# A change to a kernel

A Trainium2 kernel in raw Bass. Each change is traced through the code before it is run; then its result is given, and at the end why.

## The inputs

From the reference program:

~~~python
kernel_name = 'mk_dlrm_tower_d1_rec_r8_2fca9b'
~~~

The reference program's inputs, by name, type and shape:

~~~text
dense_ctx: float32 [512, 16]
ids: int32 [512, 32]
tbl_0: float32 [12500, 256]
tbl_1: float32 [1000, 256]
tbl_2: float32 [1000, 256]
tbl_3: float32 [1250, 256]
tbl_4: float32 [12500, 256]
tbl_5: float32 [12500, 256]
tbl_6: float32 [12500, 256]
tbl_7: float32 [1000, 256]
tbl_8: float32 [12500, 256]
tbl_9: float32 [1000, 256]
tbl_10: float32 [1250, 256]
tbl_11: float32 [1250, 256]
tbl_12: float32 [1000, 256]
tbl_13: float32 [1250, 256]
tbl_14: float32 [1000, 256]
tbl_15: float32 [1000, 256]
tbl_16: float32 [12500, 256]
tbl_17: float32 [1250, 256]
tbl_18: float32 [12500, 256]
tbl_19: float32 [1250, 256]
tbl_20: float32 [12500, 256]
tbl_21: float32 [1250, 256]
tbl_22: float32 [1250, 256]
tbl_23: float32 [1000, 256]
tbl_24: float32 [1000, 256]
tbl_25: float32 [1250, 256]
tbl_26: float32 [1250, 256]
tbl_27: float32 [1250, 256]
tbl_28: float32 [1250, 256]
tbl_29: float32 [1250, 256]
tbl_30: float32 [1000, 256]
tbl_31: float32 [1000, 256]
W_top1: float32 [512, 512]
b_top1: float32 [512]
W_top2: float32 [512, 256]
b_top2: float32 [256]
W_top3: float32 [256, 1]
~~~

## The kernel

This version passes the check below.

~~~python
from contextlib import ExitStack
import concourse.bass as bass
from concourse import mybir
F32 = mybir.dt.float32
I32 = mybir.dt.int32
ALU = mybir.AluOpType
ACT = mybir.ActivationFunctionType
P = 128
FIELDS = 32
QUADS = P // FIELDS
BATCH = 512
DIM = 256
CHUNKS = DIM // P
GROUPS = BATCH // QUADS
STEP = 16
PAIRS = STEP // 2
HALF = STEP // 2
STEPS = GROUPS // STEP
BLOCK_STEPS = 2
BLOCK = BLOCK_STEPS * STEP * QUADS
BLOCKS = BATCH // BLOCK
SLOTS = FIELDS // QUADS
H1 = 512
H2 = 256
N1 = H1 // P
N2 = H2 // P
DENSE = 16
def tower_kernel(nc, ids, tables, dense, w1, w2, vectors, y):
    with ExitStack() as ctx:
        def sb(name, shape, dt=F32):
            return ctx.enter_context(nc.sbuf_tensor(name, shape, dt))
        def psum(name, shape):
            return ctx.enter_context(nc.psum_tensor(name, shape, F32))
        def sem(name):
            return ctx.enter_context(nc.semaphore(name))
        ids_sb = sb("ids_sb", [P, GROUPS + 1], I32)
        idx = sb("idx", [P, GROUPS], I32)
        ident = sb("ident", [P, P])
        rows = sb("rows", [P, STEP, DIM])
        xt = sb("xt", [P, 2, 2, DIM])
        z = sb("z", [P, SLOTS, BATCH])
        w1_sb = sb("w1_sb", [P, SLOTS, H1])
        w2_sb = sb("w2_sb", [P, N1, H2])
        vec_sb = sb("vec_sb", [P, N1 + 2 * N2])
        h1 = sb("h1", [P, N1, BLOCK])
        h2 = sb("h2", [P, N2, BLOCK])
        y_row = sb("y_row", [1, BATCH])
        b1 = vec_sb[:, 0:N1]
        b2 = vec_sb[:, N1:N1 + N2]
        w3 = vec_sb[:, N1 + N2:N1 + 2 * N2]
        xt_ps = psum("xt_ps", [P, 2, 2, DIM])
        gram_ps = psum("gram_ps", [P, 2, HALF, P])
        act_ps = psum("act_ps", [P, 4, BLOCK])
        dve_ps = psum("dve_ps", [P, 2, BLOCK])
        h1_ps = [act_ps[:, 0, :], act_ps[:, 1, :], act_ps[:, 2, :], dve_ps[:, 0, :]]
        h2_ps = [act_ps[:, 3, :], dve_ps[:, 1, :]]
        y_ps = act_ps[0:1, 0, :]
        ids_loaded = sem("ids_loaded")
        dense_loaded = sem("dense_loaded")
        w1_loaded = sem("w1_loaded")
        w2_loaded = sem("w2_loaded")
        vec_loaded = sem("vec_loaded")
        idx_ready = sem("idx_ready")
        ident_zeroed = sem("ident_zeroed")
        ident_ready = sem("ident_ready")
        rows_landed = [sem(f"rows_landed_{n}") for n in range(STEP)]
        transposed = sem("transposed")
        xt_dve = sem("xt_dve")
        xt_act = sem("xt_act")
        gram_done = sem("gram_done")
        z_dve = sem("z_dve")
        z_act = sem("z_act")
        h1_done = sem("h1_done")
        h1_act = sem("h1_act")
        h1_dve = sem("h1_dve")
        h2_done = sem("h2_done")
        h2_act = sem("h2_act")
        h2_dve = sem("h2_dve")
        y_done = sem("y_done")
        y_free = sem("y_free")
        y_stored = sem("y_stored")
        z_by_quad = z[:].rearrange("p s (g q) -> p q g s", q=QUADS)
        def copy_dots(copy, quads, first, slot0, count):
            half, at = slot0 // HALF, slot0 % HALF
            for q in quads:
                for jq in range(QUADS):
                    lo = 1 if jq == 0 else 0
                    j0 = FIELDS * q + SLOTS * jq
                    last = copy(
                        z_by_quad[FIELDS * jq:FIELDS * (jq + 1), q, bass.ds(first, count), lo:SLOTS],
                        gram_ps[FIELDS * q:FIELDS * (q + 1), half, at:at + count, j0 + lo:j0 + SLOTS])
            return last
        block = ctx.enter_context(nc.Block())
        @block.sync
        def _(sp):
            sp.dma_start(ids_sb[:], ids).then_inc(ids_loaded, 16)
            sp.wait_ge(transposed, 2)
            sp.dma_start(z[0:FIELDS, 0, :], dense).then_inc(dense_loaded, 16)
            for n in range(SLOTS):
                sp.wait_ge(transposed, n + 3)
                sp.dma_start(w1_sb[:, n, :], w1[:, n, :]).then_inc(w1_loaded, 16)
            sp.wait_ge(transposed, SLOTS + 3)
            sp.dma_start(w2_sb[:], w2.rearrange("(k p) n -> p k n", p=P)).then_inc(w2_loaded, 16)
            sp.wait_ge(y_free, 1 + BLOCKS)
            sp.dma_start(y.rearrange("b o -> o b"), y_row[:]).then_inc(y_stored, 16)
            sp.wait_ge(y_stored, 16)
        @block.gpsimd
        def _(pool):
            nc.gpsimd.memset(ident[:], 0.0).then_inc(ident_zeroed, 1)
            pool.wait_ge(ident_zeroed, 1)
            nc.gpsimd.affine_select(out=ident[:], in_=ident[:], compare_op=ALU.not_equal, fill=1.0,
                                    base=0, pattern=[[-1, P]], channel_multiplier=1).then_inc(ident_ready, 1)
            pool.wait_ge(idx_ready, 1)
            for g in range(GROUPS):
                if g == STEP:
                    pool.wait_ge(idx_ready, 2)
                if g >= STEP:
                    pool.wait_ge(transposed, g - STEP + 1)
                pool.indirect_dma_start(rows[:, g % STEP, :], None, tables,
                                        bass.IndirectOffsetOnAxis(idx[:, g:g + 1], 0)
                                        ).then_inc(rows_landed[g % STEP], 16)
        @block.tensor
        def _(pe):
            def transpose_group(s, n, bank, place):
                pe.wait_ge(rows_landed[n], 16 * (s + 1))
                for k in range(CHUNKS):
                    last = nc.tensor.transpose(xt_ps[:, bank, place, P * k:P * (k + 1)],
                                               rows[:, n, P * k:P * (k + 1)], ident[:])
                last.then_inc(transposed, 1)
            def gram_group(n, bank, place):
                for k in range(CHUNKS):
                    x = xt[:, bank, place, P * k:P * (k + 1)]
                    last = nc.tensor.matmul(gram_ps[:, n // HALF, n % HALF, :], x, x,
                                            start=(k == 0), stop=(k == CHUNKS - 1))
                return last
            def transpose_pair(s, p):
                for place in range(2):
                    transpose_group(s, 2 * p + place, p % 2, place)
            def gram_pair(s, p):
                if p % (HALF // 2) == 0:
                    pe.wait_ge(z_dve, 2 * s + 2 * p // HALF + 1)
                    pe.wait_ge(z_act, 2 * s + 2 * p // HALF + 1)
                pe.wait_ge(xt_act if p % 2 else xt_dve, PAIRS // 2 * s + p // 2 + 1)
                gram_group(2 * p, p % 2, 0)
                gram_group(2 * p + 1, p % 2, 1).then_inc(gram_done, 1)
            def step(s, mlp=None, last=False):
                for p in range(1, PAIRS - last):
                    transpose_pair(s, p)
                    gram_pair(s, p - 1)
                    if mlp and p in mlp:
                        mlp[p]()
                if not last:
                    transpose_pair(s + 1, 0)
                    gram_pair(s, PAIRS - 1)
                    return
                transpose_group(s, STEP - 2, 1, 0)
                gram_pair(s, PAIRS - 2)
                transpose_group(s, STEP - 1, 0, 0)
                pe.wait_ge(xt_act, PAIRS // 2 * (s + 1))
                gram_group(STEP - 2, 1, 0)
                pe.wait_ge(xt_dve, PAIRS // 2 * (s + 1) + 1)
                gram_group(STEP - 1, 0, 0).then_inc(gram_done, 1)
            def h1_part(col, features):
                for m in features:
                    for s in range(SLOTS):
                        last = nc.tensor.matmul(h1_ps[m], w1_sb[:, s, P * m:P * (m + 1)],
                                                z[:, s, bass.ds(col, BLOCK)],
                                                start=(s == 0), stop=(s == SLOTS - 1))
                last.then_inc(h1_done, 1)
            def h2_all(b):
                for m in range(N2):
                    for k in range(N1):
                        if m == 0 and k in (0, N1 - 1):
                            pe.wait_ge(h1_dve if k else h1_act, b + 1)
                        last = nc.tensor.matmul(h2_ps[m], w2_sb[:, k, P * m:P * (m + 1)],
                                                h1[:, k, :], start=(k == 0), stop=(k == N1 - 1))
                    last.then_inc(h2_done, 1)
            def y_all(b):
                for m in range(N2):
                    pe.wait_ge(h2_dve if m else h2_act, b + 1)
                    last = nc.tensor.matmul(y_ps[:, :], w3[:, m:m + 1], h2[:, m, :],
                                            start=(m == 0), stop=(m == N2 - 1))
                last.then_inc(y_done, 1)
            def mlp_stages(b, col, halves):
                def first():
                    pe.wait_ge(z_dve, 2 + halves)
                    pe.wait_ge(z_act, 2 + halves)
                    pe.wait_ge(y_free, b + 1)
                    h1_part(col, range(N1 - 1))
                return {1: first, 2: lambda: h1_part(col, [N1 - 1]),
                        4: lambda: h2_all(b), 5: lambda: y_all(b)}
            pe.wait_ge(ident_ready, 1)
            transpose_pair(0, 0)
            step(0)
            pe.wait_ge(dense_loaded, 16)
            pe.wait_ge(w1_loaded, 16 * SLOTS)
            pe.wait_ge(w2_loaded, 16)
            pe.wait_ge(vec_loaded, 16)
            with pe.Fori(0, BLOCKS - 1) as b:
                step(BLOCK_STEPS * b + 1)
                step(BLOCK_STEPS * b + 2, mlp_stages(b, BLOCK * b, 2 * BLOCK_STEPS * (b + 1)))
            step(STEPS - 1, last=True)
            for _, stage in sorted(mlp_stages(BLOCKS - 1, BATCH - BLOCK, 2 * STEPS).items()):
                stage()
        @block.vector
        def _(dve):
            dve.wait_ge(ids_loaded, 16)
            for lo, hi in ((0, STEP), (STEP, GROUPS)):
                nc.vector.tensor_tensor(idx[:, lo:hi], ids_sb[:, lo:hi],
                                        ids_sb[:, GROUPS:GROUPS + 1].to_broadcast([P, hi - lo]),
                                        ALU.add).then_inc(idx_ready, 1)
            dve.sem_inc(z_dve, 2)
            dve.sem_inc(y_free, 1)
            def copy_pair(s, p):
                dve.wait_ge(transposed, STEP * s + 2 * p + 2)
                nc.vector.tensor_copy(xt[:, 0], xt_ps[:, 0]).then_inc(xt_dve, 1)
            def dots(s, slot0, count):
                dve.wait_ge(gram_done, PAIRS * s + (slot0 + count) // 2)
                return copy_dots(nc.vector.tensor_copy, (0, 1), STEP * s + slot0, slot0, count)
            def step(s, mlp=None, last=False):
                for p in range(2, PAIRS, 2):
                    copy_pair(s, p)
                    if mlp:
                        mlp[p]()
                    if p == PAIRS // 2:
                        dots(s, 0, HALF).then_inc(z_dve, 1)
                if not last:
                    copy_pair(s + 1, 0)
                    dots(s, HALF, HALF).then_inc(z_dve, 1)
                    return
                dots(s, HALF, HALF // 2)
                dve.wait_ge(transposed, STEP * (s + 1))
                nc.vector.tensor_copy(xt[:, 0, 0], xt_ps[:, 0, 0]).then_inc(xt_dve, 1)
                dots(s, HALF + HALF // 2, HALF // 2).then_inc(z_dve, 1)
            def h1_relu(b):
                m = N1 - 1
                dve.wait_ge(h1_done, 2 * b + 2)
                nc.vector.tensor_scalar(h1[:, m, :], h1_ps[m], b1[:, m:m + 1], 0.0,
                                        ALU.add, ALU.max).then_inc(h1_dve, 1)
            def h2_relu(b):
                dve.wait_ge(h2_done, 2 * b + 2)
                nc.vector.tensor_scalar(h2[:, 1, :], h2_ps[1], b2[:, 1:2], 0.0,
                                        ALU.add, ALU.max).then_inc(h2_dve, 1)
            def y_copy(b):
                dve.wait_ge(y_done, b + 1)
                nc.vector.tensor_copy(y_row[:, bass.ts(b, BLOCK)], y_ps).then_inc(y_free, 1)
            def mlp_stages(b):
                return {2: lambda: h1_relu(b), 4: lambda: h2_relu(b), 6: lambda: y_copy(b)}
            copy_pair(0, 0)
            step(0)
            dve.wait_ge(vec_loaded, 16)
            with dve.Fori(0, BLOCKS - 1) as b:
                step(BLOCK_STEPS * b + 1)
                step(BLOCK_STEPS * b + 2, mlp_stages(b))
            step(STEPS - 1, last=True)
            for _, stage in sorted(mlp_stages(BLOCKS - 1).items()):
                stage()
        @block.scalar
        def _(act):
            act.dma_start(vec_sb[:], vectors).then_inc(vec_loaded, 16)
            act.sem_inc(z_act, 2)
            def copy_pair(s, p):
                act.wait_ge(transposed, STEP * s + 2 * p + 2)
                nc.scalar.copy(xt[:, 1], xt_ps[:, 1]).then_inc(xt_act, 1)
            def dots(s, slot0, count):
                act.wait_ge(gram_done, PAIRS * s + (slot0 + count) // 2)
                return copy_dots(nc.scalar.copy, (2, 3), STEP * s + slot0, slot0, count)
            def step(s, mlp=None, last=False):
                for p in range(1, PAIRS - last, 2):
                    copy_pair(s, p)
                    if p == PAIRS // 2 - 1:
                        dots(s, 0, HALF).then_inc(z_act, 1)
                    if mlp and p in mlp:
                        mlp[p]()
                if not last:
                    dots(s, HALF, HALF).then_inc(z_act, 1)
                    return
                dots(s, HALF, HALF // 2)
                act.wait_ge(transposed, STEP * (s + 1) - 1)
                nc.scalar.copy(xt[:, 1, 0], xt_ps[:, 1, 0]).then_inc(xt_act, 1)
                dots(s, HALF + HALF // 2, HALF // 2).then_inc(z_act, 1)
            def h1_relu(b):
                act.wait_ge(h1_done, 2 * b + 1)
                for m in range(N1 - 1):
                    last = nc.scalar.activation(h1[:, m, :], h1_ps[m], ACT.Relu,
                                                bias=b1[:, m:m + 1])
                last.then_inc(h1_act, 1)
            def h2_relu(b):
                act.wait_ge(h2_done, 2 * b + 1)
                nc.scalar.activation(h2[:, 0, :], h2_ps[0], ACT.Relu,
                                     bias=b2[:, 0:1]).then_inc(h2_act, 1)
            def mlp_stages(b):
                return {1: lambda: h1_relu(b), 3: lambda: h2_relu(b)}
            step(0)
            act.wait_ge(vec_loaded, 16)
            with act.Fori(0, BLOCKS - 1) as b:
                step(BLOCK_STEPS * b + 1)
                step(BLOCK_STEPS * b + 2, mlp_stages(b))
            step(STEPS - 1, last=True)
            for _, stage in sorted(mlp_stages(BLOCKS - 1).items()):
                stage()
def interaction_weights(w_top1):
    import numpy as np
    out = np.zeros((QUADS, FIELDS, SLOTS, w_top1.shape[1]), w_top1.dtype)
    i, j = np.triu_indices(FIELDS, k=1)
    out[j // SLOTS, i, j % SLOTS] = w_top1[:len(i)]
    out[0, :DENSE, 0] = w_top1[len(i):]
    return out.reshape(P, SLOTS, -1)
def kernel(**inputs):
    import numpy as np
    import concourse.bacc as bacc
    from concourse.bass_utils import run_bass_kernel_spmd
    a = {name: np.asarray(x) for name, x in inputs.items()}
    tables = [a[f"tbl_{f}"] for f in range(FIELDS)]
    starts = np.cumsum([0] + [len(t) for t in tables[:-1]]).astype(np.int32)
    ids = a["ids"].reshape(GROUPS, QUADS, FIELDS).transpose(1, 2, 0).reshape(P, GROUPS)
    dense = np.zeros((FIELDS, BATCH), a["dense_ctx"].dtype)
    dense[:DENSE] = a["dense_ctx"].T
    arrays = {
        "ids": np.concatenate([ids, np.tile(starts, QUADS).reshape(P, 1)], axis=1),
        "tables": np.concatenate(tables, axis=0),
        "dense": dense,
        "w1": interaction_weights(a["W_top1"]),
        "w2": np.ascontiguousarray(a["W_top2"]),
        "vectors": np.ascontiguousarray(np.concatenate(
            [a[n].reshape(-1, P) for n in ("b_top1", "b_top2", "W_top3")], axis=0).T),
    }
    nc = bacc.Bacc("TRN2", target_bir_lowering=False, num_devices=1)
    args = [nc.dram_tensor(name, x.shape, mybir.dt.from_np(x.dtype), kind="ExternalInput").ap()
            for name, x in arrays.items()]
    y = nc.dram_tensor("y", (BATCH, 1), F32, kind="ExternalOutput").ap()
    tower_kernel(nc, *args, y)
    run = run_bass_kernel_spmd(nc, [arrays], core_ids=[0])
    return run.results[0]["y"]
~~~

## The check

Each version is built for the chip and then run in the instruction-level simulator with its race detector on. The run must end, and the outputs must be finite and agree with the reference within bounds. A version can fail by a data race, a semaphore race, a deadlock, NaN or inf, wrong values, a read of memory that it has not written, or a refusal by the build. The simulator fills memory that was never written with NaN and refuses most reads of bytes that still belong to an earlier tile.

## Change 1, to the kernel above

~~~diff
--- before.py
+++ after.py
@@ -12,13 +12,15 @@
 DIM = 256
 CHUNKS = DIM // P
 GROUPS = BATCH // QUADS
-STEP = 16
-PAIRS = STEP // 2
-HALF = STEP // 2
-STEPS = GROUPS // STEP
-BLOCK_STEPS = 2
-BLOCK = BLOCK_STEPS * STEP * QUADS
-BLOCKS = BATCH // BLOCK
+PAIRS = GROUPS // 2
+RING = 32
+OCTET = 8
+OCTETS = GROUPS // OCTET
+OCTET_PAIRS = OCTET // 2
+OCTET_COLS = OCTET * QUADS
+BLOCK_OCTETS = ((0, 4), (4, 8), (8, 11), (11, 14), (14, 16))
+BLOCKS = len(BLOCK_OCTETS)
+WIDEST = 4 * OCTET_COLS
 SLOTS = FIELDS // QUADS
 H1 = 512
 H2 = 256
@@ -36,25 +38,25 @@
         ids_sb = sb("ids_sb", [P, GROUPS + 1], I32)
         idx = sb("idx", [P, GROUPS], I32)
         ident = sb("ident", [P, P])
-        rows = sb("rows", [P, STEP, DIM])
+        rows = sb("rows", [P, RING, DIM])
         xt = sb("xt", [P, 2, 2, DIM])
         z = sb("z", [P, SLOTS, BATCH])
         w1_sb = sb("w1_sb", [P, SLOTS, H1])
         w2_sb = sb("w2_sb", [P, N1, H2])
         vec_sb = sb("vec_sb", [P, N1 + 2 * N2])
-        h1 = sb("h1", [P, N1, BLOCK])
-        h2 = sb("h2", [P, N2, BLOCK])
+        h1 = sb("h1", [P, N1, WIDEST])
+        h2 = sb("h2", [P, N2, WIDEST])
         y_row = sb("y_row", [1, BATCH])
         b1 = vec_sb[:, 0:N1]
         b2 = vec_sb[:, N1:N1 + N2]
         w3 = vec_sb[:, N1 + N2:N1 + 2 * N2]
         xt_ps = psum("xt_ps", [P, 2, 2, DIM])
-        gram_ps = psum("gram_ps", [P, 2, HALF, P])
-        act_ps = psum("act_ps", [P, 4, BLOCK])
-        dve_ps = psum("dve_ps", [P, 2, BLOCK])
-        h1_ps = [act_ps[:, 0, :], act_ps[:, 1, :], act_ps[:, 2, :], dve_ps[:, 0, :]]
-        h2_ps = [act_ps[:, 3, :], dve_ps[:, 1, :]]
-        y_ps = act_ps[0:1, 0, :]
+        gram_ps = psum("gram_ps", [P, 2, OCTET, P])
+        act_ps = psum("act_ps", [P, 4, WIDEST])
+        dve_ps = psum("dve_ps", [P, 4, WIDEST])
+        h1_ps = [act_ps[:, 0, :], dve_ps[:, 0, :], act_ps[:, 1, :], dve_ps[:, 1, :]]
+        h2_ps = [act_ps[:, 2, :], dve_ps[:, 2, :]]
+        y_ps = act_ps[0:1, 3, :]
         ids_loaded = sem("ids_loaded")
         dense_loaded = sem("dense_loaded")
         w1_loaded = sem("w1_loaded")
@@ -63,7 +65,7 @@
         idx_ready = sem("idx_ready")
         ident_zeroed = sem("ident_zeroed")
         ident_ready = sem("ident_ready")
-        rows_landed = [sem(f"rows_landed_{n}") for n in range(STEP)]
+        rows_landed = [sem(f"rows_landed_{n}") for n in range(RING)]
         transposed = sem("transposed")
         xt_dve = sem("xt_dve")
         xt_act = sem("xt_act")
@@ -77,19 +79,27 @@
         h2_act = sem("h2_act")
         h2_dve = sem("h2_dve")
         y_done = sem("y_done")
-        y_free = sem("y_free")
+        y_copied = sem("y_copied")
         y_stored = sem("y_stored")
         z_by_quad = z[:].rearrange("p s (g q) -> p q g s", q=QUADS)
-        def copy_dots(copy, quads, first, slot0, count):
-            half, at = slot0 // HALF, slot0 % HALF
+        def copy_dots(copy, quads, first, count):
+            o, at = first // OCTET, first % OCTET
             for q in quads:
                 for jq in range(QUADS):
                     lo = 1 if jq == 0 else 0
                     j0 = FIELDS * q + SLOTS * jq
                     last = copy(
-                        z_by_quad[FIELDS * jq:FIELDS * (jq + 1), q, bass.ds(first, count), lo:SLOTS],
-                        gram_ps[FIELDS * q:FIELDS * (q + 1), half, at:at + count, j0 + lo:j0 + SLOTS])
+                        z_by_quad[FIELDS * jq:FIELDS * (jq + 1), q, first:first + count, lo:SLOTS],
+                        gram_ps[FIELDS * q:FIELDS * (q + 1), o % 2, at:at + count, j0 + lo:j0 + SLOTS])
             return last
+        def block_cols(b):
+            lo, hi = BLOCK_OCTETS[b]
+            return OCTET_COLS * lo, OCTET_COLS * (hi - lo)
+        def block_of_pair(stage_pair):
+            for b in range(BLOCKS - 1):
+                if stage_pair == OCTET_PAIRS * BLOCK_OCTETS[b][1] + 1:
+                    return b
+            return None
         block = ctx.enter_context(nc.Block())
         @block.sync
         def _(sp):
@@ -101,7 +111,7 @@
                 sp.dma_start(w1_sb[:, n, :], w1[:, n, :]).then_inc(w1_loaded, 16)
             sp.wait_ge(transposed, SLOTS + 3)
             sp.dma_start(w2_sb[:], w2.rearrange("(k p) n -> p k n", p=P)).then_inc(w2_loaded, 16)
-            sp.wait_ge(y_free, 1 + BLOCKS)
+            sp.wait_ge(y_copied, BLOCKS)
             sp.dma_start(y.rearrange("b o -> o b"), y_row[:]).then_inc(y_stored, 16)
             sp.wait_ge(y_stored, 16)
         @block.gpsimd
@@ -112,193 +122,184 @@
                                     base=0, pattern=[[-1, P]], channel_multiplier=1).then_inc(ident_ready, 1)
             pool.wait_ge(idx_ready, 1)
             for g in range(GROUPS):
-                if g == STEP:
+                if g == OCTET:
                     pool.wait_ge(idx_ready, 2)
-                if g >= STEP:
-                    pool.wait_ge(transposed, g - STEP + 1)
-                pool.indirect_dma_start(rows[:, g % STEP, :], None, tables,
+                if g >= RING:
+                    pool.wait_ge(transposed, g - RING + 1)
+                pool.indirect_dma_start(rows[:, g % RING, :], None, tables,
                                         bass.IndirectOffsetOnAxis(idx[:, g:g + 1], 0)
-                                        ).then_inc(rows_landed[g % STEP], 16)
+                                        ).then_inc(rows_landed[g % RING], 16)
         @block.tensor
         def _(pe):
-            def transpose_group(s, n, bank, place):
-                pe.wait_ge(rows_landed[n], 16 * (s + 1))
+            def transpose_group(g, bank, place):
+                pe.wait_ge(rows_landed[g % RING], 16 * (g // RING + 1))
                 for k in range(CHUNKS):
                     last = nc.tensor.transpose(xt_ps[:, bank, place, P * k:P * (k + 1)],
-                                               rows[:, n, P * k:P * (k + 1)], ident[:])
+                                               rows[:, g % RING, P * k:P * (k + 1)], ident[:])
                 last.then_inc(transposed, 1)
-            def gram_group(n, bank, place):
+            def gram_group(g, bank, place):
                 for k in range(CHUNKS):
                     x = xt[:, bank, place, P * k:P * (k + 1)]
-                    last = nc.tensor.matmul(gram_ps[:, n // HALF, n % HALF, :], x, x,
+                    last = nc.tensor.matmul(gram_ps[:, g // OCTET % 2, g % OCTET, :], x, x,
                                             start=(k == 0), stop=(k == CHUNKS - 1))
                 return last
-            def transpose_pair(s, p):
+            def transpose_pair(pair):
                 for place in range(2):
-                    transpose_group(s, 2 * p + place, p % 2, place)
-            def gram_pair(s, p):
-                if p % (HALF // 2) == 0:
-                    pe.wait_ge(z_dve, 2 * s + 2 * p // HALF + 1)
-                    pe.wait_ge(z_act, 2 * s + 2 * p // HALF + 1)
-                pe.wait_ge(xt_act if p % 2 else xt_dve, PAIRS // 2 * s + p // 2 + 1)
-                gram_group(2 * p, p % 2, 0)
-                gram_group(2 * p + 1, p % 2, 1).then_inc(gram_done, 1)
-            def step(s, mlp=None, last=False):
-                for p in range(1, PAIRS - last):
-                    transpose_pair(s, p)
-                    gram_pair(s, p - 1)
-                    if mlp and p in mlp:
-                        mlp[p]()
-                if not last:
-                    transpose_pair(s + 1, 0)
-                    gram_pair(s, PAIRS - 1)
-                    return
-                transpose_group(s, STEP - 2, 1, 0)
-                gram_pair(s, PAIRS - 2)
-                transpose_group(s, STEP - 1, 0, 0)
-                pe.wait_ge(xt_act, PAIRS // 2 * (s + 1))
-                gram_group(STEP - 2, 1, 0)
-                pe.wait_ge(xt_dve, PAIRS // 2 * (s + 1) + 1)
-                gram_group(STEP - 1, 0, 0).then_inc(gram_done, 1)
-            def h1_part(col, features):
+                    transpose_group(2 * pair + place, pair % 2, place)
+            def gram_pair(pair):
+                octet = pair // OCTET_PAIRS
+                if pair % OCTET_PAIRS == 0 and octet >= 2:
+                    pe.wait_ge(z_dve, octet - 1)
+                    pe.wait_ge(z_act, octet - 1)
+                pe.wait_ge(xt_act if pair % 2 else xt_dve, pair // 2 + 1)
+                gram_group(2 * pair, pair % 2, 0)
+                gram_group(2 * pair + 1, pair % 2, 1).then_inc(gram_done, 1)
+            def h1_part(b, features):
+                col, n = block_cols(b)
                 for m in features:
                     for s in range(SLOTS):
-                        last = nc.tensor.matmul(h1_ps[m], w1_sb[:, s, P * m:P * (m + 1)],
-                                                z[:, s, bass.ds(col, BLOCK)],
+                        last = nc.tensor.matmul(h1_ps[m][:, 0:n], w1_sb[:, s, P * m:P * (m + 1)],
+                                                z[:, s, col:col + n],
                                                 start=(s == 0), stop=(s == SLOTS - 1))
-                last.then_inc(h1_done, 1)
+                    last.then_inc(h1_done, 1)
+            def h1_first(b):
+                pe.wait_ge(z_dve, BLOCK_OCTETS[b][1])
+                pe.wait_ge(z_act, BLOCK_OCTETS[b][1])
+                if b == 0:
+                    pe.wait_ge(dense_loaded, 16)
+                    pe.wait_ge(w1_loaded, 16 * SLOTS)
+                h1_part(b, (0, 1))
             def h2_all(b):
-                for m in range(N2):
-                    for k in range(N1):
-                        if m == 0 and k in (0, N1 - 1):
-                            pe.wait_ge(h1_dve if k else h1_act, b + 1)
-                        last = nc.tensor.matmul(h2_ps[m], w2_sb[:, k, P * m:P * (m + 1)],
-                                                h1[:, k, :], start=(k == 0), stop=(k == N1 - 1))
-                    last.then_inc(h2_done, 1)
+                _, n = block_cols(b)
+                if b == 0:
+                    pe.wait_ge(w2_loaded, 16)
+                for ks in (range(N1 - 1), (N1 - 1,)):
+                    for m in range(N2):
+                        for k in ks:
+                            if m == 0:
+                                pe.wait_ge(h1_dve if k % 2 else h1_act, 2 * b + k // 2 + 1)
+                            last = nc.tensor.matmul(h2_ps[m][:, 0:n], w2_sb[:, k, P * m:P * (m + 1)],
+                                                    h1[:, k, 0:n], start=(k == 0), stop=(k == N1 - 1))
+                        if N1 - 1 in ks:
+                            last.then_inc(h2_done, 1)
             def y_all(b):
+                _, n = block_cols(b)
+                if b == 0:
+                    pe.wait_ge(vec_loaded, 16)
                 for m in range(N2):
                     pe.wait_ge(h2_dve if m else h2_act, b + 1)
-                    last = nc.tensor.matmul(y_ps[:, :], w3[:, m:m + 1], h2[:, m, :],
+                    last = nc.tensor.matmul(y_ps[:, 0:n], w3[:, m:m + 1], h2[:, m, 0:n],
                                             start=(m == 0), stop=(m == N2 - 1))
                 last.then_inc(y_done, 1)
-            def mlp_stages(b, col, halves):
-                def first():
-                    pe.wait_ge(z_dve, 2 + halves)
-                    pe.wait_ge(z_act, 2 + halves)
-                    pe.wait_ge(y_free, b + 1)
-                    h1_part(col, range(N1 - 1))
-                return {1: first, 2: lambda: h1_part(col, [N1 - 1]),
-                        4: lambda: h2_all(b), 5: lambda: y_all(b)}
+            def mlp_at(pair):
+                for stage, ahead in ((h1_first, 0), (lambda b: h1_part(b, (2, 3)), 1), (h2_all, 3), (y_all, 4)):
+                    b = block_of_pair(pair - ahead)
+                    if b is not None:
+                        stage(b)
             pe.wait_ge(ident_ready, 1)
-            transpose_pair(0, 0)
-            step(0)
-            pe.wait_ge(dense_loaded, 16)
-            pe.wait_ge(w1_loaded, 16 * SLOTS)
-            pe.wait_ge(w2_loaded, 16)
-            pe.wait_ge(vec_loaded, 16)
-            with pe.Fori(0, BLOCKS - 1) as b:
-                step(BLOCK_STEPS * b + 1)
-                step(BLOCK_STEPS * b + 2, mlp_stages(b, BLOCK * b, 2 * BLOCK_STEPS * (b + 1)))
-            step(STEPS - 1, last=True)
-            for _, stage in sorted(mlp_stages(BLOCKS - 1, BATCH - BLOCK, 2 * STEPS).items()):
-                stage()
+            transpose_pair(0)
+            for pair in range(1, PAIRS - 1):
+                transpose_pair(pair)
+                gram_pair(pair - 1)
+                mlp_at(pair)
+            pair = PAIRS - 1
+            transpose_group(2 * pair, 1, 0)
+            gram_pair(pair - 1)
+            transpose_group(2 * pair + 1, 0, 0)
+            pe.wait_ge(xt_act, PAIRS // 2)
+            gram_group(2 * pair, 1, 0)
+            pe.wait_ge(xt_dve, PAIRS // 2 + 1)
+            gram_group(2 * pair + 1, 0, 0).then_inc(gram_done, 1)
+            h1_first(BLOCKS - 1)
+            h1_part(BLOCKS - 1, (2, 3))
+            h2_all(BLOCKS - 1)
+            y_all(BLOCKS - 1)
         @block.vector
         def _(dve):
             dve.wait_ge(ids_loaded, 16)
-            for lo, hi in ((0, STEP), (STEP, GROUPS)):
+            for lo, hi in ((0, OCTET), (OCTET, GROUPS)):
                 nc.vector.tensor_tensor(idx[:, lo:hi], ids_sb[:, lo:hi],
                                         ids_sb[:, GROUPS:GROUPS + 1].to_broadcast([P, hi - lo]),
                                         ALU.add).then_inc(idx_ready, 1)
-            dve.sem_inc(z_dve, 2)
-            dve.sem_inc(y_free, 1)
-            def copy_pair(s, p):
-                dve.wait_ge(transposed, STEP * s + 2 * p + 2)
+            def copy_pair(pair):
+                dve.wait_ge(transposed, 2 * pair + 2)
                 nc.vector.tensor_copy(xt[:, 0], xt_ps[:, 0]).then_inc(xt_dve, 1)
-            def dots(s, slot0, count):
-                dve.wait_ge(gram_done, PAIRS * s + (slot0 + count) // 2)
-                return copy_dots(nc.vector.tensor_copy, (0, 1), STEP * s + slot0, slot0, count)
-            def step(s, mlp=None, last=False):
-                for p in range(2, PAIRS, 2):
-                    copy_pair(s, p)
-                    if mlp:
-                        mlp[p]()
-                    if p == PAIRS // 2:
-                        dots(s, 0, HALF).then_inc(z_dve, 1)
-                if not last:
-                    copy_pair(s + 1, 0)
-                    dots(s, HALF, HALF).then_inc(z_dve, 1)
-                    return
-                dots(s, HALF, HALF // 2)
-                dve.wait_ge(transposed, STEP * (s + 1))
-                nc.vector.tensor_copy(xt[:, 0, 0], xt_ps[:, 0, 0]).then_inc(xt_dve, 1)
-                dots(s, HALF + HALF // 2, HALF // 2).then_inc(z_dve, 1)
+            def dots(first, count):
+                dve.wait_ge(gram_done, (first + count) // 2)
+                return copy_dots(nc.vector.tensor_copy, (0, 1), first, count)
             def h1_relu(b):
-                m = N1 - 1
-                dve.wait_ge(h1_done, 2 * b + 2)
-                nc.vector.tensor_scalar(h1[:, m, :], h1_ps[m], b1[:, m:m + 1], 0.0,
-                                        ALU.add, ALU.max).then_inc(h1_dve, 1)
+                _, n = block_cols(b)
+                for m in (1, 3):
+                    dve.wait_ge(h1_done, N1 * b + m + 1)
+                    nc.vector.tensor_scalar(h1[:, m, 0:n], h1_ps[m][:, 0:n], b1[:, m:m + 1], 0.0,
+                                            ALU.add, ALU.max).then_inc(h1_dve, 1)
             def h2_relu(b):
-                dve.wait_ge(h2_done, 2 * b + 2)
-                nc.vector.tensor_scalar(h2[:, 1, :], h2_ps[1], b2[:, 1:2], 0.0,
+                _, n = block_cols(b)
+                dve.wait_ge(h2_done, N2 * b + 2)
+                nc.vector.tensor_scalar(h2[:, 1, 0:n], h2_ps[1][:, 0:n], b2[:, 1:2], 0.0,
                                         ALU.add, ALU.max).then_inc(h2_dve, 1)
             def y_copy(b):
+                col, n = block_cols(b)
                 dve.wait_ge(y_done, b + 1)
-                nc.vector.tensor_copy(y_row[:, bass.ts(b, BLOCK)], y_ps).then_inc(y_free, 1)
-            def mlp_stages(b):
-                return {2: lambda: h1_relu(b), 4: lambda: h2_relu(b), 6: lambda: y_copy(b)}
-            copy_pair(0, 0)
-            step(0)
-            dve.wait_ge(vec_loaded, 16)
-            with dve.Fori(0, BLOCKS - 1) as b:
-                step(BLOCK_STEPS * b + 1)
-                step(BLOCK_STEPS * b + 2, mlp_stages(b))
-            step(STEPS - 1, last=True)
-            for _, stage in sorted(mlp_stages(BLOCKS - 1).items()):
-                stage()
+                nc.vector.tensor_copy(y_row[:, col:col + n], y_ps[:, 0:n]).then_inc(y_copied, 1)
+            def mlp_at(pair):
+                for stage, ahead in ((h1_relu, 1), (h2_relu, 3), (y_copy, 5)):
+                    b = block_of_pair(pair - ahead)
+                    if b is not None:
+                        if stage == h1_relu and b == 0:
+                            dve.wait_ge(vec_loaded, 16)
+                        stage(b)
+            for pair in range(0, PAIRS, 2):
+                copy_pair(pair)
+                if pair and pair % OCTET_PAIRS == 0:
+                    dots(2 * pair - OCTET, OCTET).then_inc(z_dve, 1)
+                mlp_at(pair)
+            dots(GROUPS - OCTET, OCTET // 2)
+            dve.wait_ge(transposed, GROUPS)
+            nc.vector.tensor_copy(xt[:, 0, 0], xt_ps[:, 0, 0]).then_inc(xt_dve, 1)
+            dots(GROUPS - OCTET // 2, OCTET // 2).then_inc(z_dve, 1)
+            h1_relu(BLOCKS - 1)
+            h2_relu(BLOCKS - 1)
+            y_copy(BLOCKS - 1)
         @block.scalar
         def _(act):
             act.dma_start(vec_sb[:], vectors).then_inc(vec_loaded, 16)
-            act.sem_inc(z_act, 2)
-            def copy_pair(s, p):
-                act.wait_ge(transposed, STEP * s + 2 * p + 2)
+            def copy_pair(pair):
+                act.wait_ge(transposed, 2 * pair + 2)
                 nc.scalar.copy(xt[:, 1], xt_ps[:, 1]).then_inc(xt_act, 1)
-            def dots(s, slot0, count):
-                act.wait_ge(gram_done, PAIRS * s + (slot0 + count) // 2)
-                return copy_dots(nc.scalar.copy, (2, 3), STEP * s + slot0, slot0, count)
-            def step(s, mlp=None, last=False):
-                for p in range(1, PAIRS - last, 2):
-                    copy_pair(s, p)
-                    if p == PAIRS // 2 - 1:
-                        dots(s, 0, HALF).then_inc(z_act, 1)
-                    if mlp and p in mlp:
-                        mlp[p]()
-                if not last:
-                    dots(s, HALF, HALF).then_inc(z_act, 1)
-                    return
-                dots(s, HALF, HALF // 2)
-                act.wait_ge(transposed, STEP * (s + 1) - 1)
-                nc.scalar.copy(xt[:, 1, 0], xt_ps[:, 1, 0]).then_inc(xt_act, 1)
-                dots(s, HALF + HALF // 2, HALF // 2).then_inc(z_act, 1)
+            def dots(first, count):
+                act.wait_ge(gram_done, (first + count) // 2)
+                return copy_dots(nc.scalar.copy, (2, 3), first, count)
             def h1_relu(b):
-                act.wait_ge(h1_done, 2 * b + 1)
-                for m in range(N1 - 1):
-                    last = nc.scalar.activation(h1[:, m, :], h1_ps[m], ACT.Relu,
-                                                bias=b1[:, m:m + 1])
-                last.then_inc(h1_act, 1)
+                _, n = block_cols(b)
+                for m in (0, 2):
+                    act.wait_ge(h1_done, N1 * b + m + 1)
+                    nc.scalar.activation(h1[:, m, 0:n], h1_ps[m][:, 0:n], ACT.Relu,
+                                         bias=b1[:, m:m + 1]).then_inc(h1_act, 1)
             def h2_relu(b):
-                act.wait_ge(h2_done, 2 * b + 1)
-                nc.scalar.activation(h2[:, 0, :], h2_ps[0], ACT.Relu,
+                _, n = block_cols(b)
+                act.wait_ge(h2_done, N2 * b + 1)
+                nc.scalar.activation(h2[:, 0, 0:n], h2_ps[0][:, 0:n], ACT.Relu,
                                      bias=b2[:, 0:1]).then_inc(h2_act, 1)
-            def mlp_stages(b):
-                return {1: lambda: h1_relu(b), 3: lambda: h2_relu(b)}
-            step(0)
-            act.wait_ge(vec_loaded, 16)
-            with act.Fori(0, BLOCKS - 1) as b:
-                step(BLOCK_STEPS * b + 1)
-                step(BLOCK_STEPS * b + 2, mlp_stages(b))
-            step(STEPS - 1, last=True)
-            for _, stage in sorted(mlp_stages(BLOCKS - 1).items()):
-                stage()
+            def mlp_at(pair):
+                for stage, ahead in ((h1_relu, 0), (h2_relu, 2)):
+                    b = block_of_pair(pair - ahead)
+                    if b is not None:
+                        if stage == h1_relu and b == 0:
+                            act.wait_ge(vec_loaded, 16)
+                        stage(b)
+            for pair in range(1, PAIRS - 1, 2):
+                copy_pair(pair)
+                if pair % OCTET_PAIRS == OCTET_PAIRS - 1:
+                    octet = pair // OCTET_PAIRS
+                    dots(OCTET * octet, OCTET).then_inc(z_act, 1)
+                mlp_at(pair)
+            dots(GROUPS - OCTET, OCTET // 2)
+            act.wait_ge(transposed, GROUPS - 1)
+            nc.scalar.copy(xt[:, 1, 0], xt_ps[:, 1, 0]).then_inc(xt_act, 1)
+            dots(GROUPS - OCTET // 2, OCTET // 2).then_inc(z_act, 1)
+            h1_relu(BLOCKS - 1)
+            h2_relu(BLOCKS - 1)
 def interaction_weights(w_top1):
     import numpy as np
     out = np.zeros((QUADS, FIELDS, SLOTS, w_top1.shape[1]), w_top1.dtype)
~~~

### Trace

1. Hunks in order.
- Constants: PAIRS=64, RING=32, OCTETS=16, OCTET_PAIRS=4, OCTET_COLS=32, five blocks of 128, 128, 96, 96, 64 columns, WIDEST=128.
- `rows` grows to 32 slots. `dve_ps` grows to 4×128. `h1_ps` alternates `act_ps`/`dve_ps`; `h2_ps` takes slot 2 of each; `y_ps` moves to `act_ps` slot 3.
- 32 `rows_landed` semaphores; `y_free` becomes `y_copied`.
- `copy_dots` uses static slices and half `o % 2`; helpers `block_cols`, `block_of_pair`.
- SP waits `y_copied >= 5`; Pool ring of 32.
- PE unrolled; `h1_done` per feature; `h2_all` interleaves two groups; the `y_free` wait is removed.
- DVE and ACT unrolled; the priming `sem_inc`s are removed; each does two h1 relus with separate waits.

2. Space. PSUM per partition: `xt_ps` 4096 B, `gram_ps` 8192 B, `act_ps` 2048 B, `dve_ps` 2048 B, total 16384 B, exactly eight banks. `act_ps` and `dve_ps` are one bank each. SBUF grows by 16 KiB. About 55 semaphores against the 256 on the core, of which some are reserved. It fits.

3. Schedule. `block_of_pair` matches 17, 33, 45, 57 for b=0..3; call that T. PE: `h1_first` at T, `h1_part(b,(2,3))` at T+1, `h2_all` at T+3, `y_all` at T+4. ACT (odd pairs): `h1_relu` at T, `h2_relu` at T+2. DVE (even pairs): `h1_relu` T+1, `h2_relu` T+3, `y_copy` T+5. For b=3 the latest are 61 (PE, loop ends at 62), 59 (ACT, ends at 61), 62 (DVE, ends at 62). Every stage is reached.

4. Ring. Gather g≥32 waits `transposed >= g-31`, the transpose of group g-32. PE waits `rows_landed[g % 32] >= 16*(g//32+1)`. One DMA per slot is in flight. `idx_ready` 2 at g=8 matches the split at OCTET. Closed.

5. Gram and z counts. DVE issues `dots` for octet o at pair 4(o+1), o=0..14, so `z_dve`=o+1; the tail makes 16. ACT issues octet o at pair 4o+3, pairs 3..59; the tail makes 16. `gram_pair(4o)` waits `octet - 1`, meaning octet o-2, the earlier user of that half, is copied. Can ACT's `dots` at pair 3 deadlock? It needs `gram_done >= 4`; `gram_pair(3)` needs `xt_act >= 2`, which `copy_pair(3)` gave just before. In the tail, the first `dots` reads slots 0..3 of half 1 (one bank) while PE writes slots 4..7 (the next bank); ACT and DVE read different quadrants. `xt_act` reaches 32 (31 pairs plus tail), `xt_dve` 33. These match the waits.

6. Deadlock around T=17. PE at 17: `gram_pair(16)` needs `xt_dve >= 9` from DVE `copy_pair(16)`; `h1_first` needs z counts 4, given by DVE at pair 16 and ACT at pair 15. ACT at 17 copies, then waits `h1_done >= 1` and `>= 3`. PE at 18 needs `xt_act >= 9` (already given) and then issues features 2, 3. ACT at 19 waits `gram_done >= 20`: PE at 20 runs `gram_pair(19)`, then `h2_all`, needing `h1_dve >= 2` from DVE at 18. DVE at 20: copy, dots, `h2_relu` waiting `h2_done >= 2`. PE at 21: `gram_pair(20)` needs z counts 4, then `y_all`. No cycle appears. The `w1` loads need `transposed >= 10`, long past.

7. PSUM written-bits in `h2_all`. Group m=0 opens in `act_ps`, m=1 in `dve_ps`: different banks, so the second `start` does not clear the first. No other `start` lands in either bank before k=3. The sums are right.

8. Bank sharing during h1. The Trainium skill, PSUM — Partial Sum Buffer, states that two engines touching one bank × quadrant at once collide even at disjoint columns, and that guards must go by bank. Is `act_ps` guarded between features 0 and 2?
- PE, `h1_part(0,(0,1))`: feature 0 writes `act_ps[:,0]`, `h1_done`=1; feature 1 writes `dve_ps[:,0]`, `h1_done`=2.
- ACT: `act.wait_ge(h1_done, N1 * b + m + 1)` with m=0 passes at 1; the activation reads `act_ps[:,0,0:128]`, all quadrants.
- PE at 18: `transpose_pair(18)` waits on rows only; `gram_pair(17)` waits `xt_act >= 9`. That increment comes from `copy_pair(17)`, which ACT issues before `h1_relu`. 17 % 4 ≠ 0, so there is no z wait. Then `h1_part(0,(2,3))` writes `act_ps[:,1]` with no wait on `h1_act`.
So the read of slot 0 and the write of slot 1, same bank, are unordered. The passing code wrote three features and incremented `h1_done` once before ACT read that bank.

9. The same on `dve_ps`. DVE at 18 runs `copy_pair(18)`, then relu m=1 waiting `h1_done >= 2`, already met, reading `dve_ps[:,0]`. PE at 18 writes feature 3 into `dve_ps[:,1]` with no wait on `h1_dve`. Both start shortly after `transpose_pair(18)`, so overlap in time is likely. In the tail, `h1_first(4)` and `h1_part(4,(2,3))` run back to back: feature 3 follows `h1_done`=18 after only feature 2, with DVE released at 18.

10. `h2_all` likewise. At k=0, m=0, `pe.wait_ge(h1_act, 2b+1)` covers the relu of feature 0 only; the matmul writes `act_ps[:,2]` while ACT's relu of feature 2 may read `act_ps[:,1]`. In the loop, is that ordered anyway? `gram_pair(19)` waits on `copy_pair(19)`, issued after both relus; the Trainium skill, PSUM — Partial Sum Buffer, calls ScalarE's queue strict FIFO. In the tail no such wait stands between, and m=1 writes `dve_ps[:,2]` having waited only `h1_dve >= 9`, while the relu of feature 3 reads `dve_ps[:,1]`. Another unordered pair.

11. `y_ps`. `y_all` waits `h2_act` before writing `act_ps[0:1,3]`. With `y_free` gone, who protects `y_copy(b)`? For b=0 it sits at DVE pair 22; the next write to that bank is at PE 33, after `z_dve >= 8`, incremented at pair 32, later in DVE's queue. For b=3, pair 62, `h1_first(4)` waits `z_dve >= 16`, the tail. ACT's next read of the bank follows `h1_done`, and its prior read precedes `y_done`. Closed by those waits. `y_copied` reaches 5 and columns 0..511 are all written.

12. Loads. `dense_loaded` and `w1_loaded` precede `h1_first(0)`, `w2_loaded` precedes `h2_all(0)`, `vec_loaded` precedes each engine's first use. No unwritten read: all h1/h2 accesses use `0:n`.

13. Weighing. Counts, space and accumulation hold, and no deadlock was found. The bank conflicts of steps 8–10 remain: first ACT's read of `act_ps[:,0]` against PE's write of `act_ps[:,1]` in block 0, then DVE's read of `dve_ps[:,0]` against the write of `dve_ps[:,1]`. The bytes are disjoint, so a detector working by address alone would let them through, but the check counts a PSUM bank conflict as a race. The forecast is a data race.

Verdict before the run: it fails with a data race (chance of passing: 22 in 100).

### Result

The version failed with a data race.

~~~text
PsumBankConflict: PSUM bank conflict (core 0): PE WRITE(act_ps) and the earlier Activation READ(act_ps) both use PSUM bank 6, partitions 0-31, and nothing orders them: the earlier instruction is Activation instruction #43 and engine PE is only synchronized with Activation instructions through #42.
Prior Instruction I-1879 : ACT Activation wait:S[h1_done]>=1 out=[dt.float32@h1_set:[[512, 128], [1, 128]]] in=[dt.float32@act_ps_set:[[512, 128], [1, 128]], dt.float32@vec_sb_set:[[8, 128], [1, 1]], 1, 0] func=ActivationFunctionType.Relu  update:S[h1_act]++1
Current Instruction I-798 :  PE Matmult out=[dt.float32@act_ps_set+128:[[512, 128], [1, 128]]] in=[dt.float32@z_set:[[4096, 128], [1, 128]], dt.float32@w1_sb_set+256:[[4096, 128], [1, 128]]] start_tensor_calc=True stop_tensor_calc=False tile_size=(128, 128) tile_position=(0, 0) 
~~~

## Trying a fix

Step 8 found it: ACT's activation with `h1_done` >= 1 reads slot 0 of `act_ps`, PSUM bank 6, while PE's `Matmult` at `act_ps_set+128`, feature 2, is synchronized only through Activation #42, not #43. Steps 9 and 10 name the sibling conflicts, mended here too.

~~~diff
--- before.py
+++ after.py
@@ -158,4 +158,6 @@
                 col, n = block_cols(b)
                 for m in features:
+                    if m >= 2:
+                        pe.wait_ge(h1_dve if m % 2 else h1_act, 2 * b + 1)
                     for s in range(SLOTS):
                         last = nc.tensor.matmul(h1_ps[m][:, 0:n], w1_sb[:, s, P * m:P * (m + 1)],
@@ -178,5 +180,5 @@
                         for k in ks:
                             if m == 0:
-                                pe.wait_ge(h1_dve if k % 2 else h1_act, 2 * b + k // 2 + 1)
+                                pe.wait_ge(h1_dve if k % 2 else h1_act, 2 * b + 2)
                             last = nc.tensor.matmul(h2_ps[m][:, 0:n], w2_sb[:, k, P * m:P * (m + 1)],
                                                     h1[:, k, 0:n], start=(k == 0), stop=(k == N1 - 1))
~~~

Features 2 and 3 now wait for the first relu of their bank; `h2_all` waits for both ACT relus before `act_ps[:, 2]` and both DVE relus before `dve_ps[:, 2]`. The risk is deadlock, but ACT reaches its relus at pair T and DVE at T+1, needing only PE work already issued, and the counts reach 2b+1 and 2b+2. Later banks are guarded by `h2_act` and `z_dve`. The deeper gather ring remains a small risk. Chance of passing: 91 in 100.

The patched version passed the check.

The run confirms that the added waits clear the reported conflict and bring no deadlock; the patched version was not run on a chip. It cures the fault. The `h2_all` hunk, which no run tested alone, also holds the k=1 and k=2 matmuls of m=0 in `act_ps` for the relu of feature 3 in `dve_ps`. That overlap is given up, and the waits at k=2 and k=3 repeat earlier ones. No other place needs mending.

## Why change 1 failed

The rule, from the Trainium skill's page PSUM — Partial Sum Buffer: two engines on one bank × quadrant must be ordered, even at disjoint columns. Before the change, all three features in `act_ps` were written before one `h1_done` increment released ACT; `last.then_inc(h1_done, 1)` now fires per feature.

On a chip (not run), an overlap in time raises `PSUM_COLLISION` and colliding reads mostly return wrong data, as that page states.

The trace in hindsight. Step 8 decided it and holds. The failing run settles step 13's doubt: between two engines in PSUM the detector judges by bank and quadrant, not by address alone. Step 10 placed the `dve_ps[:,2]` conflict in the tail; it also stands in the loop, where `h2_all(0)` has waited for `h1_dve >= 1` only before m=1 starts. The conflicts of steps 9 and 10 were not run separately. The pass of the patched version agrees with step 11, that `y_copy` needs no wait of its own on PE.

To carry over. When a change packs several matmul outputs into one PSUM bank and releases the reader after each output, check that every later TensorE write into that bank on the same quadrants is ordered after the reads already released, by its own wait or by an earlier wait that those reads must precede. A wait met by an instruction issued before the read on the same queue does not cover it.
